# A change to a kernel

A Trainium2 kernel in raw Bass. Each change is traced through the code before it is run; then its result is given, and at the end why.

## The inputs

From the reference program:

~~~python
kernel_name = 'mk_seq_preln_d1_jaxref_r8_e30e4d'
~~~

The reference program's inputs, by name, type and shape:

~~~text
L0_attn_resid_stream: float32 [4, 1024, 128]
L0_attn_attn_mask: int32 [2, 256]
L0_attn_W_q: float32 [16, 128, 64]
L0_attn_W_k: float32 [16, 128, 64]
L0_attn_W_v: float32 [16, 128, 64]
L0_attn_W_o: float32 [16, 64, 128]
L0_attn_b_q: float32 [16, 64]
L0_attn_b_k: float32 [16, 64]
L0_attn_b_v: float32 [16, 64]
L0_attn_b_o: float32 [128]
L0_attn_ln_w: float32 [128]
L0_attn_ln_b: float32 [128]
L0_ffn_enc_W: float32 [128, 256]
L0_ffn_enc_b: float32 [256]
L0_ffn_s2c_W: float32 [256, 64]
L0_ffn_s2c_b: float32 [64]
L0_ffn_rW1: float32 [64, 64]
L0_ffn_rb1: float32 [64]
L0_ffn_rW2: float32 [64, 8]
L0_ffn_rb2: float32 [8]
L0_ffn_We1: float32 [8, 64, 128]
L0_ffn_be1: float32 [8, 128]
L0_ffn_We2: float32 [8, 128, 64]
L0_ffn_be2: float32 [8, 64]
L0_ffn_c2s_W: float32 [64, 256]
L0_ffn_c2s_b: float32 [256]
L0_ffn_dec_W: float32 [256, 128]
L0_ffn_dec_b: float32 [128]
L0_ffn_ln_g: float32 [128]
L0_ffn_ln_b: float32 [128]
~~~

## The kernel

This version passes the check below. Parts that the changes do not touch are left out, as marked.

~~~python
from contextlib import ExitStack
import numpy as np
import concourse.bass as bass
from concourse import mybir
F32 = mybir.dt.float32
F32R = mybir.dt.float32r
ACT = mybir.ActivationFunctionType
ALU = mybir.AluOpType
AXIS_X = mybir.AxisListType.X
P = 128
B, S, D = 4, 1024, 128
NH, DH = 16, 64
HP = NH // 2
STEPS = B * HP
QT = S // P
UNITS = 2 * QT
NT = B * S // P
CH = 512
NC = B * S // CH
TC = CH // P
# ... lines 21 to 23 left out
TR = 32
EPS = 1e-5
GSTEPS = 14
DMA = 16
SPREADS = 2
BIG = 3.0e38
RING = 4
def build_program(nc, a, out):
    with ExitStack() as ctx:
        def sb(name, shape, dt=F32):
            return ctx.enter_context(nc.sbuf_tensor(name, shape, dt))
        def sem(name):
            return ctx.enter_context(nc.semaphore(name))
        X = sb("X", [P, NT, D])
# ... lines 38 to 44 left out
        BV = sb("BV", [P, NH * DH])
        BVT = sb("BVT", [P, HP])
        BO = sb("BO", [P, D])
        BQK = sb("BQK", [P, NH])
        BQKS = sb("BQKS", [P, 2])
        QKSCALE = sb("QKSCALE", [P, 1])
        LNW = sb("LNW", [P, 1])
        LNB = sb("LNB", [P, 1])
        EPST = sb("EPST", [P, 1])
        EPS4 = sb("EPS4", [P, 1])
        WQK, XTB = sb("WQK", [P, 2, P]), sb("XTB", [P, S])
        XW = sb("XW", [P, S])
        WF = sb("WF", [P, S + 2 * P], F32R)
        RAW = sb("RAW", [P, 4, CH])
        QS = sb("QS", [P, 2, S], F32R)
        KHP, KLP = (sb(name, [P, 2, 2, S], F32R) for name in ("KHP", "KLP"))
        KH, KL = ([x[:, i] for i in range(2)] for x in (KHP, KLP))
        V = sb("V", [P, QT, P])
        VR = sb("VR", [P, P // TR, QT, P])
        SSB = [sb(f"SSB{i}", [P, S]) for i in range(2)]
        PRS = sb("PRS", [P, 2 * (1 + 2 + 3 + 4) * P])
        PRL = [sb(f"PRL{i}", [P, S]) for i in range(RING)]
# ... lines 67 to 70 left out
        RSB = sb("RSB", [P, 2, CH])
        OT = sb("OT", [P, CH])
        PTZ = sb("PTZ", [P, QT * 9 * P + 2 * CH + P])
        ZN = [PTZ[:, QT * 9 * P + i * CH:QT * 9 * P + (i + 1) * CH] for i in range(2)]
        def exps_of(n):
            w = (n // 2 + 1) * P
            if n >= UNITS // 2:
                return PRL[n % RING][:, 0:w]
# ... lines 79 to 81 left out
        def turned_of(n):
            t, h = n // 2, n % 2
            w = (t + 1) * P
            r = t if h == 0 else QT - 1 - t
            c0 = r * 9 * P + h * (r + 1) * P
            return PTZ[:, c0:c0 + w]
        def turned_block(h, kt, j, rows):
            key = slice(kt * P + j * TR, kt * P + (j + 1) * TR)
            step = (9 + h) * P
            tiles = PTZ[rows, h * P:h * P + QT * step].rearrange("p (r c) -> p r c", c=step)
# ... lines 92 to 102 stand in the diff
        DECW = XW[:, 512:768].rearrange("p (m d) -> p m d", m=HB)
        C2SW = XW[:, 768:1024]
        wv = WV[:, :, :].rearrange("p h e -> p (h e)")
# ... lines 106 to 111 left out
        ENCB, S2CB, RB1 = BV[:, 0:2], BV[:, 2:3], BV[:, 3:4]
        RW2, RB2, BE1 = BV[:, 8:16], BV[:, 16:24], BV[:, 24:32]
        C2SB, BE2 = BV[:, 32:34], BV[:, 64:128]
        WE1 = WF[:, 0:S].rearrange("p (e h) -> p e h", e=E)
        RW1 = WF[:, S:S + P]
        BE2H, BE2L = WF[:, S + P:S + P + M], WF[:, S + P + M:S + 2 * P]
        SPREAD = KL[0][:, 0, :].rearrange("p (e m) -> p e m", e=E)
        GSTACK = KL[0][:, 1, P:P + CH]
        HIGH = KL[0][:, 0, :]
        HIGH1 = KL[0][:, 1, 0:P]
        ONES = BV[:, 128:256]
        FST = BV[:, 256:256 + 6 * NT].rearrange("p (t c) -> p t c", c=6)
        FMV = BV[:, 448:448 + 2 * NT].rearrange("p (t c) -> p t c", c=2)
        FSD, FRS = BV[:, 512:512 + NT], BV[:, 544:544 + NT]
        CH_ = [KH[0][:, i, 0:CH] for i in range(2)]
        CL_ = [KH[0][:, i, CH:S] for i in range(2)]
        tiled = lambda f: f.rearrange("p (t d) -> p t d", d=P)
        YF, YT = tiled(RAW[:, 0, :]), RAW[:, 1, :]
        ET = [RAW[:, 2 + i, :] for i in range(2)]
        C32, T1 = (V[:, i * TC:(i + 1) * TC, :].rearrange("p t d -> p (t d)") for i in range(2))
        GP = tiled(PRS[:, 0:CH])
        small = lambda i, n=TC * E: PRS[:, CH + i:CH + i + n]
# ... lines 134 to 137 left out
        GR, EQ = (PRS[:, 2 * CH + 256 * i:2 * CH + 256 * i + TC * E * E].rearrange("p (t e f) -> p t e f", e=E, f=E) for i in range(2))
        F = [PTZ[:, i * CH:(i + 1) * CH] for i in range(12)]
        H, GH, O, SMT = F[0:2], F[2:6], F[6], F[7:9]
        DT, DD = tiled(F[10]), tiled(F[11])
        NRM, PRO, OUT = tiled(SSB[0][:, 0:CH]), tiled(SSB[0][:, CH:S]), tiled(SSB[1][:, 0:CH])
        ST2, MV2, SD2, RS2 = (sb("ST2", [P, TC, 6]), sb("MV2", [P, TC, 2]), sb("SD2", [P, TC]), sb("RS2", [P, TC]))
        SP_ = [ctx.enter_context(nc.psum_tensor(f"SPS{i}", [P, S], F32)) for i in range(2)]
# ... lines 145 to 151 stand in the diff
        x_loaded = [sem(f"x_loaded{b}") for b in range(B)]
        scale_set = sem("scale_set")
        mask_step = sem("mask_step")
# ... lines 155 to 161 stand in the diff
        x_staged = [sem(f"x_staged{c}") for c in range(2)]
        keys_spread = [sem(f"keys_spread{c}") for c in range(2)]
        qk_filled = sem("qk_filled"); qk_evac = sem("qk_evac")
        v_filled = sem("v_filled"); v_evac = sem("v_evac")
        q_rounded = sem("q_rounded"); k_rounded = sem("k_rounded"); q_split = sem("q_split"); k_split = sem("k_split")
        s_filled = sem("s_filled"); s_masked = sem("s_masked"); exp_done = sem("exp_done")
# ... lines 168 to 171 left out
        bias_filled = sem("bias_filled"); bias_ready = sem("bias_ready")
# ... lines 173 to 201 left out
        NORM_TILES = (slice(0, QT), slice(QT, NT))
# ... lines 203 to 213 left out
        def stage_x(sp, it, c):
            part = bass.ds(((it // HP) % B) * S + c * CH, CH)
            sp.wait_ge(v_filled, it * 2 + c - 1)
            sp.nop(nofuse=True)
            sp.dma_start(XTB[:, c * CH:(c + 1) * CH], xt_dram[:, part]).then_inc(x_staged[c], DMA)
        def stage(sp, it):
            pair = it % HP
            if not (isinstance(it, int) and it == 0):
                sp.wait_ge(qk_evac, it * 4)
                sp.nop(nofuse=True)
            sp.dma_start(WQK[:, :, 0:DH], a["W_q"][bass.ds(pair * 2, 2), :, :].rearrange("h d e -> d h e")).then_inc(staged, DMA)
            sp.dma_start(WQK[:, :, DH:P], a["W_k"][bass.ds(pair * 2, 2), :, :].rearrange("h d e -> d h e")).then_inc(staged, DMA)
            if not (isinstance(it, int) and it == 0):
                sp.dma_start(BQKS[:, :], BQK[:, bass.ds(pair * 2, 2)]).then_inc(staged, DMA)
        def spread(sp, it, par, c):
            part = slice(c * CH, (c + 1) * CH)
            sp.wait_ge(k_split, it * 4 + 2 * c + 2)
            for x in (KH[par], KL[par]):
                sp.dma_start(x[0:DH, :, part].bitcast(F32), x[DH:P, :, part].bitcast(F32)).then_inc(keys_spread[c], DMA)
        def store_v(sp, it, par):
            sp.wait_ge(v_evac, it * 2 + 2)
            sp.dma_start(v_dram[par], V[:, :, :].rearrange("p t c -> p (t c)")).then_inc(v_stored[par], DMA)
        def spread_v(sp, it, half, par, c):
            sp.wait_ge(v_stored[par], (half + 1) * DMA)
            sp.nop(nofuse=True)
            if not (isinstance(it, int) and it == 0):
                sp.wait_ge(pv_done, (it - 1) * QT + (c + 1) * TC)
# ... lines 241 to 244 left out
        def spread_sums(sp, it):
# ... lines 246 to 249 left out
            for h in range(2):
                sp.dma_start(RSB[h * DH:(h + 1) * DH, :, :], rcp_dram[h].rearrange("g r c -> g (r c)").partition_broadcast(DH)).then_inc(r_spread, DMA)
        @block.sync
        def _(sp):
            x_tiles = a["x"].rearrange("b (t p) d -> p (b t) d", p=P)
            def load_x(b):
                sp.dma_start(X[:, b * QT:(b + 1) * QT, :], x_tiles[:, b * QT:(b + 1) * QT, :]).then_inc(x_loaded[b], DMA)
# ... lines 257 to 259 left out
            sp.dma_start(BQK[0:DH, :], a["b_q"].rearrange("h e -> e h"), allow_slow_non_contiguous=True).then_inc(bqk_loaded, DMA)
            sp.dma_start(BQK[DH:P, :], a["b_k"].rearrange("h e -> e h"), allow_slow_non_contiguous=True).then_inc(bqk_loaded, DMA)
# ... lines 262 to 266 left out
            sp.dma_start(WO[:, :, :], a["W_o"].rearrange("(p h) e d -> (h e) p d", h=2)).then_inc(wo_loaded, DMA)
            sp.dma_start(BO[:, :], a["b_o"].partition_broadcast(P)).then_inc(wo_loaded, DMA)
            sp.dma_start(BVT[:, :], a["b_v"].rearrange("(p h) e -> (h e) p", h=2), allow_slow_non_contiguous=True).then_inc(wo_loaded, DMA)
# ... lines 270 to 287 stand in the diff
                    store_v(sp, 0, 0)
                else:
                    spread_sums(sp, it - 1)
                if last:
                    load_ffn()
                else:
                    stage(sp, it + 2)
# ... lines 295 to 311 stand in the diff
                for dst, src in [(WE1_RAW[r], a["We1"].rearrange("e m h -> m e h")) for r in (slice(0, M), slice(M, P))] + \
                        [(W2, a["We2"].rearrange("e h m -> h e m")), (DECW, a["dec_W"].rearrange("(m p) d -> p m d", p=P)),
                         (C2SW[0:M], a["c2s_W"]), (C2SW[M:P], a["c2s_W"]), (ENCW, a["enc_W"]),
# ... lines 315 to 330 left out
            spread_sums(sp, STEPS - 1)
# ... lines 332 to 336 left out
                store(c)
            sp.wait_ge(stored, NC * DMA)
        def split_q(gp, it, s):
# ... lines 340 to 350 stand in the diff
            h, c = s % 2, s // 2
# ... lines 352 to 360 stand in the diff
            gp.wait_ge(out_copied, it * 2 + g + 1)
            xs = X[:, bass.ds((it // HP) * QT + g * TC, TC), :]
            gp.tensor_tensor(xs, xs, OT[:, :].rearrange("p (t d) -> p t d", d=D), ALU.add).then_inc(out_evac, 1)
        @block.gpsimd
        def _(gp):
# ... lines 366 to 370 left out
            gp.affine_select(out=MASK[:, S - P:S], in_=MASK[:, S - P:S], compare_op=ALU.is_ge, fill=BIG,
# ... lines 372 to 374 left out
            gp.wait_ge(lower_set, 1)
            gp.affine_select(out=LOWER[:, :, :], in_=LOWER[:, :, :], compare_op=ALU.is_gt, fill=0.0,
                             base=0, pattern=[[1, E], [-1, E]], channel_multiplier=0).then_inc(lower_set, 1)
# ... lines 378 to 386 stand in the diff
                        gp.wait_ge(s_filled, it * UNITS)
                    for s in range(4):
                        split_k(gp, it + 1, 1 - par, s)
# ... lines 390 to 402 stand in the diff
                if not last:
                    for s in (2, 3):
                        split_q(gp, it + 1, s)
                    gp.wait_ge(q_split, it * 4 + 8)
# ... lines 407 to 412 stand in the diff
                gp.tensor_tensor(YF, X[:, bass.ds(c * TC, TC), :],
                                 FMV[:, bass.ds(c * TC, TC), 0:1].broadcast_to([P, TC, D]), ALU.subtract).then_inc(f_centred, 1)
                gp.wait_ge(f_centred, k + 1)
                gp.tensor_tensor(YF, YF, FRS[:, bass.ds(c * TC, TC)].unsqueeze(2).broadcast_to([P, TC, D]), ALU.mult).then_inc(f_y, 1)
            def finish(c):
                gp.wait_ge(g_y, c + 1)
                gp.tensor_tensor(PRO, NRM, LNG.unsqueeze(1).broadcast_to([P, TC, D]), ALU.mult).then_inc(nrm_free, 1)
                gp.wait_ge(nrm_free, c + 2)
                gp.tensor_tensor(OUT, PRO, LNBB.unsqueeze(1).broadcast_to([P, TC, D]), ALU.add).then_inc(f_shifted, 1)
                gp.wait_ge(f_shifted, c + 1)
                gp.tensor_tensor(OUT, OUT, X[:, bass.ds(c * TC, TC), :], ALU.add).then_inc(f_out, 1)
                gp.wait_ge(stored, (c + 1) * DMA)
            gp.wait_ge(f_weights, 1)
            gp.tensor_tensor(SPREAD[0:2 * LOW], IDENT[0:2 * LOW, 0:E].unsqueeze(2).broadcast_to([2 * LOW, E, P]),
                             IDENT[0:2 * LOW, LOW:LOW + E].unsqueeze(2).broadcast_to([2 * LOW, E, P]), ALU.add).then_inc(f_spread, 1)
# ... lines 428 to 430 left out
            add_out(gp, STEPS - 1, 0)
            add_out(gp, STEPS - 1, 1)
            gp.wait_ge(exp_done, STEPS * UNITS)
# ... lines 434 to 439 left out
                else:
                    finish(c - 1)
            each_chunk(gp, chunk)
# ... lines 443 to 451 stand in the diff
        def side(x, it):
            if isinstance(it, int):
                return x[:, it % 2]
# ... lines 455 to 457 left out
        def pe_qk(pe, it, s, bank):
            h, c = s % 2, s // 2
            pe.matmul(bank, WQK[:, h, :], XTB[:, c * CH:(c + 1) * CH], start=True, stop=True).then_inc(qk_filled, 1)
        def pe_v(pe, it, s, bank):
            for k in range(TC):
                t = s * TC + k
                last = pe.matmul(bank[:, k * P:(k + 1) * P], XTB[:, t * P:(t + 1) * P],
                                 WV[:, bass.ds((it % HP) * 2, 2), :].rearrange("p h e -> p (h e)"), start=True, stop=True)
            last.then_inc(v_filled, 1)
        def pe_scores(pe, it, n):
            t, h = n // 2, n % 2
            w = (t + 1) * P
            q, kh, kl = QS[:, h, t * P:(t + 1) * P], side(KHP, it)[:, h, :], side(KLP, it)[:, h, :]
            for c0 in range(0, w, CH):
                wc = max(min(CH, w - c0), 256)
                pe.matmul(SP_[n % 2][:, c0:c0 + wc], q, kh[:, c0:c0 + wc], start=True, stop=False)
                last = pe.matmul(SP_[n % 2][:, c0:c0 + wc], q, kl[:, c0:c0 + wc], start=False, stop=True)
            last.then_inc(s_filled, 1)
        def pe_values(pe, it, *blocks):
            for kt in blocks:
                if kt == 0:
                    pe.wait_ge(turned, it * UNITS + UNITS)
# ... lines 480 to 482 left out
                for j in range(P // TR):
                    for i in range(P // TR):
                        rows = slice(i * TR, (i + 1) * TR)
                        for h in range(2):
                            last = pe.matmul(ZB[h * DH:(h + 1) * DH, i, kt * TR:QT * TR], VR[rows, j, kt, h * DH:(h + 1) * DH],
                                             turned_block(h, kt, j, rows), start=(kt == 0 and j == 0),
                                             stop=(kt == QT - 1 and j == P // TR - 1))
                last.then_inc(pv_done, 1)
        def pe_out(pe, it, g, bank):
            pe.wait_ge(zn_done, it * 4 + 4)
            for i in range(TC):
                last = pe.matmul(bank[:, i * P:(i + 1) * P], ZN[g][:, i * P:(i + 1) * P],
                                 WO[:, bass.ds(it % HP, 1), :].rearrange("p o d -> p (o d)"), start=True, stop=True)
# ... lines 496 to 502 stand in the diff
        def pe_step(pe, it, first, last):
            def scores(*units):
                for n in units:
                    if n in (0, UNITS // 2):
                        c = n // (UNITS // 2)
                        pe.wait_ge(keys_spread[c], spread_count(it))
                        pe.wait_ge(q_split, it * 4 + 2 * c + 2)
                    wait(pe, s_masked, it * UNITS + n - 1)
                    pe_scores(pe, it, n)
            def qk(s):
                if last:
# ... lines 514 to 532 stand in the diff
            def values(*blocks):
                if first:
                    return
                if blocks[0] == 0:
                    if last:
                        pe.wait_ge(out_copied, it * 2 - 2)
                        pe.wait_ge(v_evac, it * 2 + 2)
                    else:
                        pe.wait_ge(qk_evac, it * 4 + 8)
                pe_values(pe, it - 1, *blocks)
            def out_of(g):
                if not first:
                    pe_out(pe, it - 1, g, TB[g])
# ... lines 546 to 564 stand in the diff
            scores(13)
            values(6, 7)
# ... lines 567 to 605 left out
        def pe_hidden(pe, c, par, e):
            wait(pe, f_relu, c * E + e - 1)
            pe.matmul(TB[e % 2][:, :], WE1[:, e, :], CH_[par], start=True, stop=False)
            pe.matmul(TB[e % 2][:, :], WE1[:, e, :], CL_[par], start=False, stop=True).then_inc(f_h, 1)
# ... lines 610 to 614 left out
        def pe_experts(pe, c, p):
# ... lines 616 to 618 left out
            for e in (2 * p, 2 * p + 1):
                last = pe.matmul(Z[(e % 2) * M:(e % 2 + 1) * M, :], W2[:, e, :], GH[e % 4], start=(p == 0), stop=(e == E - 1))
            if p == E // 2 - 1:
                for be2 in (BE2H, BE2L):
                    last = pe.matmul(Z[0:M, :], be2[0:2 * LOW], GSTACK[0:2 * LOW], start=False, stop=be2 is BE2L)
            last.then_inc(f_w2, 1)
        def pe_c2s(pe, c, m, bank=MB):
            if m == 0:
                pe.wait_ge(f_o, c + 1)
            elif bank is MB:
                pe.wait_ge(f_smt, c * 2 + 1)
            pe.matmul(bank[:, :], C2SW[:, m * P:(m + 1) * P], O, start=True, stop=True).then_inc(f_c2s, 1)
        def pe_decode(pe, c):
            pe.wait_ge(f_smt, c * 2 + 2)
            for k in range(TC):
                for m in range(HB):
                    last = pe.matmul(MB[:, k * P:(k + 1) * P], SMT[m][:, k * P:(k + 1) * P], DECW[:, m, :], start=(m == 0), stop=(m == HB - 1))
            last.then_inc(f_dec, 1)
        @block.tensor
        def _(pe):
            pe.wait_ge(pool_const, 1)
            turn_norm(pe, 0)
# ... lines 641 to 657 stand in the diff
            pe_step(pe, STEPS - 1, False, True)
            it = STEPS - 1
            pe.wait_ge(s_masked, STEPS * UNITS)
            pe.wait_ge(f_weights, 7)
            pe.matmul(GB[0][:, 0:D], ONES, DECW[:, 0, :], start=True, stop=False)
            pe.matmul(GB[0][:, 0:D], ONES, DECW[:, 1, :], start=False, stop=True)
            pe.matmul(GB[0][:, D:D + 8], S2CW[:, 0, :], ONES[:, 0:8], start=True, stop=False)
            pe.matmul(GB[0][:, D:D + 8], S2CW[:, 1, :], ONES[:, 0:8], start=False, stop=True).then_inc(f_sums, 1)
            pe_norm_turn(pe, 0)
            pe.wait_ge(out_copied, STEPS * 2 - 2)
# ... lines 668 to 676 left out
            pe_out(pe, it, 0, Z)
            pe_out(pe, it, 1, MB)
            pe.wait_ge(f_biases, 2)
            def chunk(c, par, first, last):
# ... lines 681 to 687 left out
                if first:
                    pe.wait_ge(f_spread, 1)
                    pe.wait_ge(out_copied, STEPS * 2)
# ... lines 691 to 720 left out
            each_chunk(pe, chunk)
            pe_c2s(pe, NC - 1, 0)
# ... lines 723 to 731 stand in the diff
            v.transpose(turned_of(n), exps_of(n)).then_inc(turned, 1)
        def dve_reciprocal(v, it, par):
            v.wait_ge(exp_done, it * UNITS + UNITS)
            sums = RCP[:, :, :].rearrange("p g (t s) -> p g t s", t=TC)[:, :, :, 0:2]
            v.reciprocal(sums, L[:, par * UNITS:(par + 1) * UNITS].rearrange("p (g t h) -> p g t h", g=2, h=2)).then_inc(rcp_done, 1)
            v.wait_ge(rcp_done, it + 2)
            v.transpose(RT[:, :, :].rearrange("p g c -> p (g c)"), RCP[:, :, :].rearrange("p g c -> p (g c)")).then_inc(rcp_turned, 1)
        def dve_zn(v, it, k):
            g, banks = k % 2, slice(2 - k // 2 * 2, 4 - k // 2 * 2)
            v.wait_ge(pv_done, it * QT + QT)
            v.wait_ge(r_spread, it * (2 * DMA) + 2 * DMA)
            v.nop(nofuse=True)
            v.tensor_tensor(ZN[g].rearrange("p (t i r) -> p i t r", i=P // TR, r=TR)[:, banks],
                            ZB[:, banks, g * P:(g + 1) * P].rearrange("p i (t r) -> p i t r", r=TR),
                            RSB[:, g, :].rearrange("p (i t r) -> p i t r", t=TC, r=TR)[:, banks], ALU.mult).then_inc(zn_done, 1)
        def dve_bias(v):
            v.wait_ge(bias_filled, 1)
            v.tensor_tensor(BO[:, :], BO[:, :], TB[0][:, 0:D], ALU.add).then_inc(bias_ready, 1)
        def dve_prepare(v, n):
            if n == 0:
                v.wait_ge(f_high, 2)
                v.tensor_tensor(WF[M:P, 0:S], XTB[M:P, :], HIGH[M:P].bitcast(F32), ALU.subtract).then_inc(f_weights, 1)
            if n == 1:
                v.wait_ge(f_high, 4)
                v.tensor_tensor(RW1[M:P], RW1_RAW[M:P], HIGH1[M:P].bitcast(F32), ALU.subtract).then_inc(f_weights, 1)
                v.tensor_copy(BE2H[0:2 * LOW], BE2[0:2 * LOW]).then_inc(f_high, 1)
                v.wait_ge(f_high, 5)
                v.tensor_tensor(BE2L[0:2 * LOW], BE2[0:2 * LOW], BE2H[0:2 * LOW].bitcast(F32), ALU.subtract).then_inc(f_weights, 1)
                for w in (ENCB, C2SB, S2CW, DECW):
                    v.tensor_scalar(w, w, 0.5, None, ALU.mult).then_inc(f_weights, 1)
        def dve_biases(v):
            v.wait_ge(f_sums, 1)
            v.tensor_tensor(DECB, DECB, GB[0][:, 0:D], ALU.add).then_inc(f_biases, 1)
            v.tensor_tensor(S2CB, S2CB, GB[0][:, D:D + 1], ALU.add).then_inc(f_biases, 1)
        def f_norm_stats(v, tiles):
            for t in tiles:
                v.bn_stats(FST[:, t, :], X[:, t, :]).then_inc(f_stats, 1)
            for t in tiles:
                v.wait_ge(f_stats, t + 1)
                v.bn_aggr(FMV[:, t, :], FST[:, t, :]).then_inc(f_aggr, 1)
        def f_norm_scale(v, i):
            v.wait_ge(f_sd, i + 1)
            v.reciprocal(FRS[:, FNORM[i]], FSD[:, FNORM[i]]).then_inc(f_rs, 1)
        def dve_mask(v, it, par, n):
            w = (n // 2 + 1) * P
            v.wait_ge(s_filled, it * UNITS + n + 1)
            wait(v, exp_done, it * UNITS + n - 1)
# ... lines 779 to 784 stand in the diff
            def turn(*units):
                for n in units:
# ... lines 787 to 790 left out
            def stats(n):
                if last:
                    if n == 1:
                        v.wait_ge(out_evac, (STEPS - HP) * 2 + 1)
# ... lines 795 to 797 left out
                    dve_reciprocal(v, it - 1, 1 - par)
            def zn(k):
# ... lines 800 to 816 stand in the diff
            stats(2)
            turn(0, 1)
            stats(3)
            mask(7)
            mask(8)
            turn(2, 3)
            stats(4)
            mask(9)
            mask(10)
            turn(4, 5)
            stats(5)
            mask(11)
            turn(6, 7)
            mask(12)
# ... lines 831 to 850 left out
        def gates_1(v, c):
            v.wait_ge(f_lg, c + 1)
            s = c * GSTEPS
            v.tensor_tensor(LG, per(A1[:, 0:TC * E]), RB2.unsqueeze(1).broadcast_to([P, TC, E]), ALU.add).then_inc(gate_step, 1)
# ... lines 855 to 857 left out
            v.tensor_tensor(LM, LG, MX.unsqueeze(2).broadcast_to([P, TC, E]), ALU.subtract).then_inc(gate_step, 1)
        def gates_2(v, c, beside):
# ... lines 860 to 863 left out
            def step(op, n):
                op.then_inc(gate_step, 1)
                if n in beside:
                    beside[n]()
                v.wait_ge(gate_step, s + n)
# ... lines 869 to 881 left out
            v.tensor_tensor(twice(GP), G1.unsqueeze(2).broadcast_to([P, TC, 2, E]),
                            RG.unsqueeze(2).unsqueeze(3).broadcast_to([P, TC, 2, E]), ALU.mult).then_inc(f_gates, 1)
        def dve_gates_low(v, c):
            low = slice(LOW, 2 * LOW)
            v.wait_ge(f_ghigh, c + 1)
            v.tensor_tensor(GSTACK[low], GB[0][low], GSTACK[low].bitcast(F32), ALU.subtract).then_inc(f_glow, 1)
        def dve_low(v, c, par):
            v.wait_ge(f_c32, c * 2 + 2)
            v.tensor_tensor(CL_[par], C32, CH_[par].bitcast(F32), ALU.subtract).then_inc(f_cl, 1)
        def dve_gate(v, c, e):
# ... lines 892 to 894 left out
            v.tensor_tensor(GH[e % 4], H[e % 2], GB[e % 2], ALU.mult).then_inc(f_gh, 1)
        def dve_decoded(v, c):
            v.wait_ge(f_dec, c + 1)
            v.tensor_tensor(DD, tiled(MB[:, :]), DECB.unsqueeze(1).broadcast_to([P, TC, D]), ALU.add).then_inc(f_d, 1)
        def dve_out_stats(v, c):
            v.wait_ge(f_dt, c + 1)
            for k in range(TC):
                v.bn_stats(ST2[:, k, :], DT[:, k, :]).then_inc(g_stats, 1)
            for k in range(TC):
                v.wait_ge(g_stats, c * TC + k + 1)
                v.nop(nofuse=True)
                v.bn_aggr(MV2[:, k, :], ST2[:, k, :]).then_inc(g_aggr, 1)
        def dve_out_norm(v, c):
            v.wait_ge(g_sd, c + 1)
            v.reciprocal(RS2[:, :], SD2[:, :]).then_inc(g_rs, 1)
            v.wait_ge(g_rs, c + 1)
            v.wait_ge(nrm_free, c + 1)
            for k in range(TC):
                last = v.tensor_scalar(NRM[:, k, :], DT[:, k, :], MV2[:, k, 0:1], RS2[:, k:k + 1], ALU.subtract, ALU.mult)
            last.then_inc(g_y, 1)
        @block.vector
        def _(v):
            v.memset(QKSCALE[0:DH, :], -(DH ** -0.5)).then_inc(scale_set, 1)
            v.memset(QKSCALE[DH:P, :], 1.0).then_inc(scale_set, 1)
# ... lines 919 to 962 stand in the diff
                dve_turn(v, it, n)
            dve_reciprocal(v, it, 1)
# ... lines 965 to 971 left out
            def chunk(c, par, first, last):
# ... lines 973 to 981 left out
                if first:
                    v.wait_ge(out_evac, STEPS * 2 + 1)
# ... lines 984 to 1000 left out
        def norm_out(act, b):
            for r in range(2):
                act.wait_ge(xt_turned, 2 * b + r + 1)
                act.activation(XST[b][:, r * CH:(r + 1) * CH], NB[b][r], ACT.Identity,
                               bias=LNB[:, 0:1], scale=LNW[:, 0:1]).then_inc(xt_ready, 1)
        def act_qk(act, it, s, bias, bank):
            h, c = s % 2, s // 2
            act.wait_ge(qk_filled, it * 4 + s + 1)
            if not (isinstance(it, int) and it == 0):
                act.wait_ge(q_split, (it - 1) * 4 + s + 1)
                act.wait_ge(k_split, (it - 1) * 4 + s + 1)
                act.nop(nofuse=True)
            act.activation(RAW[:, s, :], bank, ACT.Identity, bias=bias[:, h:h + 1], scale=QKSCALE[:, 0:1]).then_inc(qk_evac, 1)
        def weight_halves(act, r):
            act.wait_ge(f_loaded, FFN_LOADS * DMA)
            raw, high, stack = ((XTB[:, :], HIGH, WF[:, 0:S]), (RW1_RAW, HIGH1, RW1))[r // 2]
            if r % 2 == 0:
                act.activation(high, raw, ACT.Copy).then_inc(f_high, 1)
            else:
                act.activation(stack[0:M], raw[0:M], ACT.Copy).then_inc(f_high, 1)
        def f_deviations(act, i):
            act.wait_ge(f_aggr, FNORM[i].stop)
            act.activation(FSD[:, FNORM[i]], FMV[:, FNORM[i], 1], ACT.Sqrt, bias=EPST[:, 0:1]).then_inc(f_sd, 1)
        def act_exp(act, it, par, n):
            w = (n // 2 + 1) * P
            col = par * UNITS + n
            act.wait_ge(s_masked, it * UNITS + n + 1)
            wait(act, turned, it * UNITS + (n + 1 - RING if n >= UNITS // 2 + RING else n + 1 + RING - UNITS if n >= UNITS // 2 else n + 1 - UNITS))
            act.activation(exps_of(n), SSB[n % 2][:, 0:w], ACT.Exp, bias=NM[:, col:col + 1], scale=-1.0,
                           accum_out=L[:, col:col + 1]).then_inc(exp_done, 1)
        def act_v(act, it, s, bank):
            act.wait_ge(v_filled, it * 2 + s + 1)
            act.activation(V[:, s * TC:(s + 1) * TC, :], bank.rearrange("p (t d) -> p t d", d=P), ACT.Copy).then_inc(v_evac, 1)
# ... lines 1034 to 1037 left out
        def act_step(act, it, half, par, first, last):
            def exps_to(n0, n1):
                for n in range(n0, n1):
                    act_exp(act, it, par, n)
            def qk(s):
                if not last:
                    act_qk(act, it + 1, s, BQKS, ZB[:, (s + 2) % 4, :])
            def out_of(g):
                if not first:
                    act_out(act, it - 1, g, TB[g])
            def v_of(s):
                if not last:
                    if s == 0:
                        act.wait_ge(v_stored[par], (half + 1) * DMA)
                    act_v(act, it + 1, s, ZB[:, 2 + s, :])
# ... lines 1053 to 1069 stand in the diff
            v_of(0)
            if last:
                weight_halves(act, 3)
            exps_to(13, 14)
# ... lines 1074 to 1077 left out
            exps_to(14, 15)
            out_of(1)
            exps_to(15, 16)
        @block.scalar
        def _(act):
            act.wait_ge(scale_set, 4)
            act.activation(NSD2[:, 0:1], EPST[:, 0:1], ACT.Sqrt).then_inc(ln_sd, 1)
            def norm_deviations(i, t):
                act.wait_ge(ln_aggr, t.stop)
                act.activation(NSD[:, t], NMV[:, t, 1], ACT.Sqrt, bias=EPST[:, 0:1]).then_inc(ln_sd, 1)
                act.wait_ge(ln_step, i * 5 + 3)
                act.activation(NSD2[:, t], NVAR[:, t], ACT.Sqrt, bias=EPST[:, 0:1]).then_inc(ln_sd, 1)
            norm_deviations(0, NORM_TILES[0])
            act.wait_ge(ln_loaded, 2 * DMA)
# ... lines 1092 to 1108 stand in the diff
            def turn_of(k):
                act.wait_ge(f_turned, k + 1)
                act.activation(YT, A0, ACT.Copy).then_inc(f_yt, 1)
            def encoded(c):
                for m, bank in ((0, A1), (1, A0)):
                    act.wait_ge(f_enc, c * 2 + m + 1)
                    act.activation(ET[m], bank, ACT.Tanh, bias=ENCB[:, m:m + 1], scale=0.5).then_inc(f_et, 1)
            def cont(c, par):
                act.wait_ge(f_s2c, c + 1)
                wait(act, f_cl, c)
                act.activation(C32, A1, ACT.Identity, bias=S2CB).then_inc(f_c32, 1)
                act.activation(CH_[par], A1, ACT.Identity, bias=S2CB).then_inc(f_c32, 1)
            def routed(c):
                act.wait_ge(f_r1, c + 1)
                act.activation(T1, A0, ACT.Tanh, bias=RB1).then_inc(f_t1, 1)
# ... lines 1124 to 1129 left out
            def hidden(c, e):
                act.wait_ge(f_h, c * E + e + 1)
                wait(act, f_gh, c * E + e - 1)
                act.activation(H[e % 2], TB[e % 2][:, :], ACT.Relu, bias=BE1[:, e:e + 1]).then_inc(f_relu, 1)
            def experts(c):
                act.wait_ge(f_w2, c * 4 + 4)
                act.activation(O, Z[:, :], ACT.Copy).then_inc(f_o, 1)
            def out_hidden(c, m, bank=MB):
                act.wait_ge(f_c2s, c * 2 + m + 1)
                act.activation(SMT[m], bank[:, :], ACT.Tanh, bias=C2SB[:, m:m + 1], scale=0.5).then_inc(f_smt, 1)
            def decoded(c):
                act.wait_ge(f_d, c + 1)
                act.activation(DT, DD, ACT.Tanh, scale=0.5).then_inc(f_dt, 1)
            def out_deviation(c):
                act.wait_ge(g_aggr, (c + 1) * TC)
                act.activation(SD2[:, :], MV2[:, :, 1], ACT.Sqrt, bias=EPS4[:, 0:1]).then_inc(g_sd, 1)
# ... lines 1146 to 1212 left out
~~~

## The check

Each version is built for the chip and then run in the instruction-level simulator with its race detector on. The run must end, and the outputs must be finite and agree with the reference within bounds. A version can fail by a data race, a semaphore race, a deadlock, NaN or inf, wrong values, a read of memory that it has not written, or a refusal by the build. The simulator fills memory that was never written with NaN and refuses most reads of bytes that still belong to an earlier tile. The race detector takes semaphore waits and drains, with what follows from them, as order. Queue order serves between TensorE's matmuls and transposes, except in the row-tile case below; on another engine it does not order a compute instruction's write after an earlier compute instruction's read, whatever the distance. It also counts as data races, when nothing orders them, two engines on one PSUM bank and 32-partition quadrant, reads included; two matmuls from different row tiles of one tiling mode into one bank and quadrant; and two Pool instructions in which different Q7 cores both read or both write the same 16 partitions, the cores being counted from each operand's start partition. A wait on an engine's compute instruction covers its earlier compute instructions. Most reads of SBUF or PSUM bytes last written under another tensor's name are refused, padding included.

## Change 1, to the kernel above

~~~diff
--- before.py
+++ after.py
@@ -92,11 +92,11 @@
             if h == 0:
                 return tiles[:, kt:QT, key]
             return tiles[:, 0:QT - kt, key][:, ::-1, :]
-        NST = PRL[3][:, 0:6 * NT].rearrange("p (t c) -> p t c", c=6)
-        NMV = PRL[3][:, 6 * NT:8 * NT].rearrange("p (t c) -> p t c", c=2)
-        NSD, NRS, NVAR, NSD2, NRS2, NSCALE = (PRL[3][:, (8 + i) * NT:(9 + i) * NT] for i in range(6))
-        NY = [t[:, :].rearrange("p (t d) -> p t d", d=D) for t in (SSB[0], SSB[1], SSB[0], PRL[2])]
-        XST = [XTB[:, :]] + [PTZ[:, i * S:(i + 1) * S] for i in range(B - 1)]
+        NST = BV[:, 0:6 * NT].rearrange("p (t c) -> p t c", c=6)
+        NMV = BV[:, 6 * NT:8 * NT].rearrange("p (t c) -> p t c", c=2)
+        NSD, NRS, NVAR, NSD2, NRS2, NSCALE = (BV[:, (8 + i) * NT:(9 + i) * NT] for i in range(6))
+        NY = [t.rearrange("p (t d) -> p t d", d=D) for t in (SSB[0][:, :], XW[:, :], PRL[3][:, :], RSB[:, :, :].rearrange("p g c -> p (g c)"))]
+        XST = [XTB[:, :], turned_of(UNITS - 2), turned_of(UNITS - 1), PTZ[:, QT * 9 * P:QT * 9 * P + 2 * CH]]
         LOWER = sb("LOWER", [P, E, E])
         WE1_RAW = XTB[:, :].rearrange("p (e h) -> p e h", e=E)
         W2 = XW[:, 0:E * M].rearrange("p (e m) -> p e m", e=E)
@@ -145,7 +145,8 @@
         ZB = ctx.enter_context(nc.psum_tensor("ZB", [P, P // TR, CH], F32))
         TB, Z, MB = [ZB[:, 0, :], ZB[:, 1, :]], ZB[:, 2, :], ZB[:, 3, :]
         NB = [(SP_[0][:, 0:CH], SP_[0][:, CH:S]), (SP_[1][:, 0:CH], SP_[1][:, CH:S])]
-        NB += [NB[0], (TB[0], TB[1])]
+        NB = [NB[0], (TB[0], TB[1]), (Z, MB), (TB[0], TB[1])]
+        QKB = [MB, Z, SP_[1][:, 0:CH], SP_[1][:, CH:S]]
         GB = [SP_[0][:, 0:CH], SP_[0][:, CH:S]]
         A0, A1 = SP_[1][:, 0:CH], SP_[1][:, CH:S]
         wv_loaded = sem("wv_loaded"); wo_loaded = sem("wo_loaded"); bqk_loaded = sem("bqk_loaded")
@@ -155,7 +156,7 @@
         pool_const = sem("pool_const")
         ln_loaded = sem("ln_loaded")
         ln_stats = sem("ln_stats"); ln_aggr = sem("ln_aggr"); ln_sd = sem("ln_sd"); ln_step = sem("ln_step")
-        ln_y = sem("ln_y")
+        ln_y = sem("ln_y"); ln_centred = sem("ln_centred"); ln_y3 = sem("ln_y3")
         xt_turned = sem("xt_turned"); xt_ready = sem("xt_ready"); bo_added = sem("bo_added")
         xt_stored = [sem(f"xt_stored{b}") for b in range(B)]
         staged = sem("staged")
@@ -270,18 +271,11 @@
             def store_xt(b):
                 sp.wait_ge(xt_ready, 2 * b + 2)
                 sp.dma_start(xt_dram[:, b * S:(b + 1) * S], XST[b]).then_inc(xt_stored[b], DMA)
-            store_xt(0)
-            sp.wait_ge(xt_stored[0], DMA)
+            spread(sp, 0, 0, 0)
             sp.wait_ge(pool_const, 3)
             stage(sp, 1)
-            for c in range(2):
-                spread(sp, 0, 0, c)
-            for c in range(2):
-                stage_x(sp, 1, c)
-            for b in range(1, B):
-                store_xt(b)
-            for b in range(1, B):
-                sp.wait_ge(xt_stored[b], DMA)
+            spread(sp, 0, 0, 1)
+            store_xt(0)
             def body(it, half, par, first, last):
                 nhalf = half + 1 if par else half
                 if first:
@@ -295,17 +289,24 @@
                     spread(sp, it + 1, 1 - par, 0)
                     spread(sp, it + 1, 1 - par, 1)
                 spread_v(sp, it, half, par, 0)
+                if first:
+                    for b in range(1, B):
+                        store_xt(b)
+                    sp.wait_ge(xt_stored[0], DMA)
                 if not last:
                     stage_x(sp, it + 2, 0)
                     stage_x(sp, it + 2, 1)
                 spread_v(sp, it, half, par, 1)
                 if not last:
                     store_v(sp, it + 1, 1 - par)
+                if first:
+                    for b in range(1, B):
+                        sp.wait_ge(xt_stored[b], DMA)
             def load_ffn():
                 sp.wait_ge(v_filled, STEPS * 2)
                 sp.wait_ge(staged, staged_count(STEPS))
                 for c in range(2):
-                    sp.wait_ge(x_staged[c], STEPS * DMA)
+                    sp.wait_ge(x_staged[c], (STEPS - 1) * DMA)
                 sp.wait_ge(zeroed, 1)
                 col = lambda x: x.rearrange("(o p) -> p o", o=1)
                 n = 0
@@ -340,11 +341,11 @@
             h, c = s % 2, s // 2
             part = slice(c * CH, (c + 1) * CH)
             q, high = RAW[0:DH, s, :], QS[0:DH, h, part]
+            gp.wait_ge(qk_evac, it * 4 + s + 1)
             if not (isinstance(it, int) and it == 0):
-                gp.wait_ge(qk_evac, it * 4 + s + 1)
                 gp.wait_ge(s_filled, (it - 1) * UNITS + UNITS // 2 + c * (UNITS // 2))
-                gp.nop(nofuse=True)
-                gp.tensor_copy(high, q).then_inc(q_rounded, 1)
+            gp.nop(nofuse=True)
+            gp.tensor_copy(high, q).then_inc(q_rounded, 1)
             gp.wait_ge(q_rounded, it * 4 + s + 1)
             gp.tensor_tensor(QS[DH:P, h, part], q, high.bitcast(F32), ALU.subtract).then_inc(q_split, 1)
         def split_k(gp, it, par, s):
@@ -352,9 +353,8 @@
             part = slice(c * CH, (c + 1) * CH)
             k, high = RAW[DH:P, s, :], KH[par][DH:P, h, part]
             gp.wait_ge(qk_evac, it * 4 + s + 1)
-            if not (isinstance(it, int) and it == 0):
-                gp.nop(nofuse=True)
-                gp.tensor_copy(high, k).then_inc(k_rounded, 1)
+            gp.nop(nofuse=True)
+            gp.tensor_copy(high, k).then_inc(k_rounded, 1)
             gp.wait_ge(k_rounded, it * 4 + s + 1)
             gp.tensor_tensor(KL[par][DH:P, h, part], k, high.bitcast(F32), ALU.subtract).then_inc(k_split, 1)
         def add_out(gp, it, g):
@@ -378,9 +378,20 @@
             gp.wait_ge(bqk_loaded, 2 * DMA)
             gp.wait_ge(scale_set, 4)
             gp.tensor_scalar(BQK[:, :], BQK[:, :], QKSCALE[:, 0:1], None, ALU.mult).then_inc(pool_const, 1)
-            for s in range(4):
+            for s in (0, 1):
+                split_q(gp, 0, s)
+            gp.wait_ge(k_split, 2)
+            for s in (2, 3):
                 split_k(gp, 0, 0, s)
+            for s in (2, 3):
                 split_q(gp, 0, s)
+            gp.wait_ge(x_loaded[B - 1], DMA)
+            gp.wait_ge(ln_step, 10)
+            t = slice((B - 1) * QT, B * QT)
+            gp.tensor_tensor(NY[B - 1], X[:, t, :], NMV[:, t, 0:1].broadcast_to([P, QT, D]), ALU.subtract).then_inc(ln_centred, 1)
+            gp.wait_ge(ln_centred, 1)
+            gp.tensor_tensor(NY[B - 1], NY[B - 1], NSCALE[:, t].unsqueeze(2).broadcast_to([P, QT, D]), ALU.mult).then_inc(ln_y3, 1)
+            gp.wait_ge(q_split, 4)
             def body(it, half, par, first, last):
                 if not last:
                     if not first:
@@ -390,13 +401,6 @@
                     for s in (0, 1):
                         split_q(gp, it + 1, s)
                     gp.wait_ge(q_split, it * 4 + 6)
-                if first:
-                    gp.wait_ge(bias_ready, 1)
-                    for b in range(B):
-                        gp.wait_ge(ln_y, 2 * b + 2)
-                        gp.tensor_tensor(X[:, b * QT:(b + 1) * QT, :], X[:, b * QT:(b + 1) * QT, :],
-                                         BO[:, :].unsqueeze(1).broadcast_to([P, QT, D]), ALU.add).then_inc(bo_added, 1)
-                    gp.wait_ge(bo_added, B)
                 if not first:
                     add_out(gp, it - 1, 0)
                     gp.wait_ge(out_evac, it * 2)
@@ -407,6 +411,16 @@
                 if not first:
                     add_out(gp, it - 1, 1)
                     gp.wait_ge(out_evac, it * 2 + 1)
+                if first:
+                    gp.wait_ge(bias_ready, 1)
+                    for b in range(B):
+                        if b < B - 1:
+                            gp.wait_ge(ln_y, 2 * b + 2)
+                        else:
+                            gp.wait_ge(ln_y3, 1)
+                        gp.tensor_tensor(X[:, b * QT:(b + 1) * QT, :], X[:, b * QT:(b + 1) * QT, :],
+                                         BO[:, :].unsqueeze(1).broadcast_to([P, QT, D]), ALU.add).then_inc(bo_added, 1)
+                    gp.wait_ge(bo_added, B)
             each_step(gp, body)
             def norm_in(c, k):
                 wait(gp, f_turned, k)
@@ -443,9 +457,10 @@
             finish(NC - 1)
         def turn_norm(pe, b):
             for r in range(2):
-                pe.wait_ge(ln_y, 2 * b + r + 1)
-                if b == 2:
-                    pe.wait_ge(xt_ready, r + 1)
+                if b < B - 1:
+                    pe.wait_ge(ln_y, 2 * b + r + 1)
+                else:
+                    pe.wait_ge(ln_y3, 1)
                 for k in range(TC):
                     last = pe.transpose(NB[b][r][:, k * P:(k + 1) * P], NY[b][:, r * TC + k, :], IDENT[:, :])
                 last.then_inc(xt_turned, 1)
@@ -496,7 +511,7 @@
             last.then_inc(out_filled, 1)
         def pe_bias(pe):
             pe.wait_ge(wo_loaded, 3 * DMA)
-            pe.wait_ge(qk_evac, 8)
+            pe.wait_ge(xt_ready, 2 * B)
             for p in range(HP):
                 last = pe.matmul(TB[0][:, 0:D], BVT[:, p:p + 1].broadcast_to([P, P]), WO[:, p, :], start=(p == 0), stop=(p == HP - 1))
             last.then_inc(bias_filled, 1)
@@ -514,19 +529,21 @@
                     return
                 if s == 0:
                     pe.wait_ge(staged, staged_count(it + 1))
-                    pe.wait_ge(x_staged[0], (it + 1) * DMA)
+                    if not first:
+                        pe.wait_ge(x_staged[0], it * DMA)
                     pe.wait_ge(v_evac, it * 2 + 2)
                 if s == 2:
-                    pe.wait_ge(x_staged[1], (it + 1) * DMA)
+                    if not first:
+                        pe.wait_ge(x_staged[1], it * DMA)
                     wait(pe, out_copied, it * 2 - 2)
                     if first:
-                        pe.wait_ge(xt_ready, 2 * B)
+                        pe.wait_ge(v_evac, 2)
                 pe_qk(pe, it + 1, s, ZB[:, (s + 2) % 4, :])
             def v_of(s):
                 if last:
                     return
                 if first:
-                    pe.wait_ge(qk_evac, 8)
+                    pe.wait_ge(xt_ready, 6)
                 else:
                     pe.wait_ge(zn_done, it * 4 - 2)
                 pe_v(pe, it + 1, s, ZB[:, 2 + s, :])
@@ -546,19 +563,24 @@
             scores(0)
             qk(0)
             qk(1)
-            if first:
-                pe.wait_ge(v_evac, 2)
-                turn_norm(pe, B - 1)
             qk(2)
             scores(1)
             qk(3)
             scores(2, 3, 4)
             values(0)
             scores(5, 6)
+            if first:
+                pe.wait_ge(qk_evac, 8)
+                turn_norm(pe, 1)
             values(1)
             scores(7, 8)
+            if first:
+                turn_norm(pe, 2)
             values(2)
             scores(9, 10)
+            if first:
+                pe.wait_ge(xt_ready, 4)
+                turn_norm(pe, 3)
             values(3)
             scores(11, 12)
             values(4, 5)
@@ -641,17 +663,11 @@
             pe.wait_ge(staged, staged_count(0))
             for s in range(4):
                 pe.wait_ge(xt_ready, 1 + s // 2)
-                if s >= 2:
-                    pe.wait_ge(k_rounded, s - 1)
-                pe_qk(pe, 0, s, (MB, Z)[s % 2])
-            turn_norm(pe, 1)
-            turn_norm(pe, 2)
+                pe_qk(pe, 0, s, QKB[s])
             pe.wait_ge(wv_loaded, DMA)
             pe_v(pe, 0, 0, TB[0])
             pe_v(pe, 0, 1, TB[1])
             pe.wait_ge(qk_evac, 4)
-            pe.wait_ge(k_rounded, 4)
-            pe.wait_ge(xt_ready, 2 * B - 2)
             pe_step(pe, 0, True, False)
             with pe.Fori(0, STEPS - 2) as j:
                 pe_step(pe, j + 1, False, False)
@@ -723,9 +739,6 @@
             pe_c2s(pe, NC - 1, 1, A0)
             pe_decode(pe, NC - 1)
         def dve_turn(v, it, n, after=False):
-            if isinstance(it, int) and it == 0 and n == 0:
-                for b in range(1, B):
-                    v.wait_ge(xt_stored[b], DMA)
             v.wait_ge(exp_done, it * UNITS + n + 1)
             if n % 2 == 0 and after:
                 v.wait_ge(pv_done, (it - 1) * QT + n // 2 + 1)
@@ -779,6 +792,30 @@
             v.nop(nofuse=True)
             v.tensor_tensor_reduce(out=SSB[n % 2][:, 0:w], in0=SP_[n % 2][:, 0:w], in1=MASK[:, S - w:S], scale=1.0, scalar=BIG,
                                    op0=ALU.add, op1=ALU.min, accum_out=NM[:, par * UNITS + n:par * UNITS + n + 1]).then_inc(s_masked, 1)
+        def norm_stats(v, b):
+            v.wait_ge(x_loaded[b], DMA)
+            for k in range(b * QT, (b + 1) * QT):
+                v.bn_stats(NST[:, k, :], X[:, k, :]).then_inc(ln_stats, 1)
+            for k in range(b * QT, (b + 1) * QT):
+                v.wait_ge(ln_stats, k + 1)
+                v.bn_aggr(NMV[:, k, :], NST[:, k, :]).then_inc(ln_aggr, 1)
+        def norm_scale(v, i, t):
+            def step(op, n):
+                op.then_inc(ln_step, 1)
+                v.wait_ge(ln_step, i * 5 + n)
+            v.wait_ge(ln_sd, 2 * i + 2)
+            step(v.reciprocal(NRS[:, t], NSD[:, t]), 1)
+            step(v.tensor_tensor(NVAR[:, t], NMV[:, t, 1], NRS[:, t], ALU.mult), 2)
+            v.tensor_tensor(NVAR[:, t], NVAR[:, t], NRS[:, t], ALU.mult).then_inc(ln_step, 1)
+            v.wait_ge(ln_sd, 2 * i + 3)
+            step(v.reciprocal(NRS2[:, t], NSD2[:, t]), 4)
+            step(v.tensor_tensor(NSCALE[:, t], NRS[:, t], NRS2[:, t], ALU.mult), 5)
+        def norm_apply(v, b):
+            for k in range(QT):
+                t = b * QT + k
+                op = v.tensor_scalar(NY[b][:, k, :], X[:, t, :], NMV[:, t, 0:1], NSCALE[:, t:t + 1], ALU.subtract, ALU.mult)
+                if k % TC == TC - 1:
+                    op.then_inc(ln_y, 1)
         def dve_step(v, it, half, par, first, last):
             def mask(n):
                 dve_mask(v, it, par, n)
@@ -800,17 +837,24 @@
                 if not first:
                     dve_zn(v, it - 1, k)
             mask(0)
+            if first:
+                mask(1)
+                norm_scale(v, 1, NORM_TILES[1])
+                norm_apply(v, 1)
             if last:
                 v.memset(BV[:, 0:P], 0.0).then_inc(zeroed, 1)
                 v.memset(ONES, 1.0).then_inc(zeroed, 1)
             turn_back(13)
             turn_back(14)
-            mask(1)
+            if not first:
+                mask(1)
             mask(2)
             turn_back(15)
             back()
             mask(3)
             mask(4)
+            if first:
+                norm_apply(v, 2)
             stats(1)
             mask(5)
             mask(6)
@@ -919,44 +963,24 @@
             v.memset(EPST[:, :], EPS).then_inc(scale_set, 1)
             v.memset(EPS4[:, :], 4 * EPS).then_inc(scale_set, 1)
             v.memset(RCP[:, :, :], 1.0).then_inc(rcp_done, 1)
-            def norm_stats(b):
-                v.wait_ge(x_loaded[b], DMA)
-                for k in range(b * QT, (b + 1) * QT):
-                    v.bn_stats(NST[:, k, :], X[:, k, :]).then_inc(ln_stats, 1)
-                for k in range(b * QT, (b + 1) * QT):
-                    v.wait_ge(ln_stats, k + 1)
-                    v.bn_aggr(NMV[:, k, :], NST[:, k, :]).then_inc(ln_aggr, 1)
-            def norm_scale(i, t):
-                def step(op, n):
-                    op.then_inc(ln_step, 1)
-                    v.wait_ge(ln_step, i * 5 + n)
-                v.wait_ge(ln_sd, 2 * i + 2)
-                step(v.reciprocal(NRS[:, t], NSD[:, t]), 1)
-                step(v.tensor_tensor(NVAR[:, t], NMV[:, t, 1], NRS[:, t], ALU.mult), 2)
-                v.tensor_tensor(NVAR[:, t], NVAR[:, t], NRS[:, t], ALU.mult).then_inc(ln_step, 1)
-                v.wait_ge(ln_sd, 2 * i + 3)
-                step(v.reciprocal(NRS2[:, t], NSD2[:, t]), 4)
-                step(v.tensor_tensor(NSCALE[:, t], NRS[:, t], NRS2[:, t], ALU.mult), 5)
-            def norm_apply(b):
-                if b == 2:
-                    v.wait_ge(xt_turned, 2)
-                for k in range(QT):
-                    t = b * QT + k
-                    op = v.tensor_scalar(NY[b][:, k, :], X[:, t, :], NMV[:, t, 0:1], NSCALE[:, t:t + 1], ALU.subtract, ALU.mult)
-                    if k % TC == TC - 1:
-                        op.then_inc(ln_y, 1)
-            norm_stats(0)
-            norm_scale(0, NORM_TILES[0])
-            norm_apply(0)
-            for b in range(1, B):
-                norm_stats(b)
-            norm_scale(1, NORM_TILES[1])
-            norm_apply(1)
-            norm_apply(2)
-            norm_apply(3)
+            norm_stats(v, 0)
+            norm_scale(v, 0, NORM_TILES[0])
+            norm_apply(v, 0)
+            norm_stats(v, 1)
+            for s in range(2):
+                k, high = RAW[DH:P, s, :], KH[0][DH:P, s, 0:CH]
+                v.wait_ge(qk_evac, s + 1)
+                v.tensor_copy(high, k).then_inc(k_rounded, 1)
+                v.wait_ge(k_rounded, s + 1)
+                v.tensor_tensor(KL[0][DH:P, s, 0:CH], k, high.bitcast(F32), ALU.subtract).then_inc(k_split, 1)
+            norm_stats(v, 2)
+            norm_stats(v, 3)
             v.wait_ge(pool_const, 2)
             def body(it, half, par, first, last):
                 dve_step(v, it, half, par, first, last)
+                if first:
+                    for b in range(1, B):
+                        v.wait_ge(xt_stored[b], DMA)
             each_step(v, body)
             it = STEPS - 1
             for n in range(UNITS - 3, UNITS):
@@ -1053,17 +1077,22 @@
             qk(0)
             exps_to(0, 1)
             qk(1)
-            if first:
-                norm_out(act, B - 1)
             qk(2)
             qk(3)
-            exps_to(1, 9)
+            exps_to(1, 7)
+            if first:
+                norm_out(act, 1)
+            exps_to(7, 9)
+            if first:
+                norm_out(act, 2)
             if last:
                 weight_halves(act, 0)
             exps_to(9, 10)
             if last:
                 weight_halves(act, 1)
             exps_to(10, 11)
+            if first:
+                norm_out(act, 3)
             if last:
                 weight_halves(act, 2)
             exps_to(11, 13)
@@ -1092,17 +1121,10 @@
             norm_out(act, 0)
             act.wait_ge(pool_const, 3)
             for s in range(4):
-                act_qk(act, 0, s, BQK, (MB, Z)[s % 2])
-                part = slice(s // 2 * CH, (s // 2 + 1) * CH)
-                for rows, x, rounded in ((slice(0, DH), QS, q_rounded), (slice(DH, P), KH[0], k_rounded)):
-                    act.activation(x[rows, s % 2, part], (MB, Z)[s % 2][rows, :], ACT.Identity,
-                                   bias=BQK[rows, s % 2:s % 2 + 1], scale=QKSCALE[rows, 0:1]).then_inc(rounded, 1)
-                if s == 1:
-                    norm_deviations(1, NORM_TILES[1])
-            norm_out(act, 1)
-            norm_out(act, 2)
+                act_qk(act, 0, s, BQK, QKB[s])
             act_v(act, 0, 0, TB[0])
             act_v(act, 0, 1, TB[1])
+            norm_deviations(1, NORM_TILES[1])
             def body(it, half, par, first, last):
                 act_step(act, it, half, par, first, last)
             each_step(act, body)
~~~

### Trace

1. Hunks in order.
- Norm statistics move to `BV[:, 0:448]`. `NY` becomes SSB[0], XW, PRL[3], RSB. `XST[1..3]` become `turned_of(14)`, `turned_of(15)` and the ZN area.
- `NB[1..3]` become (TB0,TB1), (Z,MB), (TB0,TB1). New `QKB = [MB, Z, SP_[1] halves]`.
- New semaphores `ln_centred`, `ln_y3`.
- SP prologue: spread 0, stage 1, spread 1, `store_xt(0)`. `stage_x(1)` is gone. Stores 1..3 move into the first body. `x_staged` counts drop by one.
- Pool: rounding copies at it 0, new split order, norm of batch 3, BO add moved later.
- PE: `turn_norm` 1..3 move into step 0. Waits change in `pe_bias`, `qk`, `v_of` and the prologue.
- DVE: splits keys 0 and 1, `norm_scale(1)` and `norm_apply` 1, 2 inside step 0, `xt_stored` waits after step 0.
- ACT: one evacuation per qk bank, `norm_deviations(1)` after `act_v`, `norm_out` 1..3 inside step 0.

2. XST addresses. `turned_of(14)`: t=7, h=0, r=7, c0=8064, columns 8064:9088. `turned_of(15)`: r=0, c0=128, columns 128:1152. XST[3] is 9216:10240. Each is 1024 wide. Do turns of step 0 hit them? Odd unit n starts at (r·9+r+1)·128 with r=7−t: n=1 gives 9088:9216, n=13 gives 1408:2304. Unit 0 covers 0:128. The slots are disjoint. Units 14 and 15 are turned through `turn_back` at it 1, and `dve_zn` first runs at it 1, both behind the new `v.wait_ge(xt_stored[b], DMA)`. That wait closes the overwrite.

3. Prologue PSUM, pe_qk. The four banks MB, Z, SP_[1] low and high are distinct, so the removed `k_rounded` waits guard no reuse. ACT is the only reader. `scores(0)` writes SP_[0] and `scores(1)` writes SP_[1], behind `pe.wait_ge(qk_evac, 4)`, which also covers `norm_out(0)` as an earlier ACT instruction. `pe_v(0,·)` into TB0/TB1 has no earlier user. `qk(0)` waits `v_evac >= 2`, so qk(2), qk(3) into TB0/TB1 follow `act_v`.

4. `k_rounded`. DVE increments it for s=0 and s=1. Pool's `split_k(0,0,2)` sits behind `gp.wait_ge(k_split, 2)`, which only the two DVE subtracts can meet, so values 3 and 4 come from Pool afterwards. `k_split` runs 1, 2 on DVE and 3, 4 on Pool, matching `spread` waits 2 and 4. DVE operands RAW, KH and KL all start at partition 64, one quadrant for both inputs.

5. `q_rounded` at it 0 is Pool only: split_q 0, 1, later 2, 3 give 1..4. Can a Pool k access overlap a q access on the same cores? The k splits for s=2,3 (start partition 64) follow `wait k_split 2` but no wait on `q_split`. Split_q(0,1)'s subtract reads partitions 0..63 from start 0 and writes `QS[64:128]` from start 64. Split_k(2)'s copy reads RAW[64:128] and writes KH[64:128], both counted from start 64. Counting cores from each operand's start, core 0 writes partitions 64..79 in both, and the reads cover different partitions. Next, split_k(3)'s subtract (reads and writes 64..127) against split_q(2)'s copy (reads and writes 0..63): disjoint partitions. No pair has different cores on the same 16 partitions.

6. The new full-width Pool op. `tensor_tensor(NY[3], X, NMV...)` starts at partition 0 with 128 partitions, so partitions 64..79 are written by core 4 and read by core 4. Its Pool neighbour is split_q(0,3)'s subtract:
`gp.tensor_tensor(QS[DH:P, h, part], q, high...).then_inc(q_split, 1)`
This writes partitions 64..79 with core 0, counted from start 64. That is the stated Pool conflict unless an order exists. Between them stand `gp.wait_ge(x_loaded[B - 1], DMA)` and `gp.wait_ge(ln_step, 10)`. The direct wait `gp.wait_ge(q_split, 4)` comes only after both new ops.

7. Does `ln_step >= 10` imply `q_split >= 4`? Value 10 comes from `norm_scale(v, 1, ...)`, placed after `mask(0)` and `mask(1)` of step 0. `mask(1)` waits `s_filled >= 2`. On PE, `scores(1)` comes after `qk(0)`, `qk(1)`, `qk(2)`. Scores(0) waits `q_split >= 2` only. The qk waits are `staged`, `v_evac 2` and `out_copied`, with no q_split. `norm_scale` also waits `ln_sd` 4 and 5, from `norm_deviations(1)` in the ACT prologue, which waits `ln_aggr 32` and `ln_step 8`. ACT has not yet run `act_qk(1, s)` with its `q_split >= s+1` waits. `mask(1)` waits `exp_done >= 0`. `staged_count(1)` covers `stage(sp,1)`, after `spread(0,0,0)` (`k_split 2`), `pool_const 3` and `qk_evac 4`. No chain reaches `q_split 4`, nor `q_split 3`.

8. Split_k(3)'s subtract reads partitions 64..127 from start 64. Split_q(2) and (3) wait `q_rounded` 3 and 4 on later Pool copies, and a wait covers earlier Pool instructions, so split_k(3) is ordered. Only the last subtract, the one raising `q_split` to 4, stays uncovered; the wait on `q_rounded 4` covers split_q(2). That subtract and the centring op both write partitions 64..127 from different cores. The Trainium skill (GPSIMD Engine Reference) states that consecutive Pool instructions are no barrier between the Q7 cores. Elapsed time gives the detector no order.

9. Does the other side close? `wait q_split 4` after the norm orders the body's split_k against the earlier subtract. The mult op (`ln_y3`) is not awaited before the first body: split_k(1,1,0) waits `qk_evac 5`, then copies RAW[64:128] from start 64 while the mult reads and writes partitions 64..127 with cores 4..7. `qk_evac 5` comes from `act_qk(1,0)`, which waits `q_split 1`, `k_split 1` and `qk_filled 5`; none follow `ln_y3`. This is a second unordered pair of the same kind. The printed body lines show no wait for `ln_y3` at first.

10. Remaining PSUM reuse. `turn_norm(1)` into TB waits `qk_evac 8`, which also frees Z and MB for `turn_norm(2)`. `turn_norm(3)` waits `xt_ready 4`. `v_of` waits `xt_ready 6`, `pe_bias` waits 8. All closed.

11. Deadlock check. DVE `norm_scale(1)` needs `ln_sd 5`. ACT's prologue gives it after `ln_step 8`, which DVE reaches after `mask(1)`. `s_filled 2` needs only `v_evac 2`, issued before `norm_deviations(1)`. `mask(1)` needs no exp. PE qk(2), qk(3) wait for no ACT evacuation. No cycle appears.

12. `x_staged`. Bodies it=0..30 stage it+2, 31 DMAs per half, matching `(STEPS - 1) * DMA`. PE at it 1 waits 16 for the body 0 stage. `stage_x(2)` waits `v_filled` 3 and 4, after `wait xt_stored[0]`, which orders both the DRAM read and the XTB overwrite. PRL[3] as NY[2] is read by `turn_norm(2)`, before `scores(9,10)`; exp 11 follows `s_masked 12`, hence those transposes. RSB is overwritten at it 1; that ordering rests on left-out `spread_sums` lines.

13. Weighing. No build refusal, hang or unwritten read was found. The first fault met is on Pool in the prologue: split_q(0,3)'s subtract writing `QS[64:128]` against the 128-partition centring op on RSB, with `wait_ge(q_split, 4)` placed after instead of before. It is unordered on every schedule. The mult against the first body's split_k follows. The forecast is a data race under the Q7-core rule.

Verdict before the run: it fails with a data race (chance of passing: 17 in 100).

### Result

The version failed with a data race.

~~~text
RaceCondition: Serialization hazard (Pool instruction with Q7 core 0 writing SBUF partitions 64-79 then Pool instruction with Q7 core 4 writing SBUF partitions 64-79): the earlier instruction is Pool instruction #25 and engine Pool is only synchronized with Pool instructions through #24 when the current instruction issues; two Q7 cores both reading, or both writing, the same 16 SBUF partitions at the same time can corrupt data and hang the Pool engine (seen on trn2 hardware). Make the Pool engine wait for the earlier instruction's completion before it issues the current one.
Earlier instruction:
I-444 :  PL TensorTensor wait:S[q_rounded]>=4 out=[dt.float32r@QS_set+132608:[[2048, 64], [1, 512]]] in=[dt.float32@RAW_set+1536:[[2048, 64], [1, 512]], dt.float32@QS_set+1536:[[2048, 64], [1, 512]]] op=AluOpType.subtract  update:S[q_split]++1
Current instruction:
I-447 :  PL TensorTensor wait:S[ln_step]>=10 out=[dt.float32@RSB_set:[[1024, 128], [1, 1024]]] in=[dt.float32@X_set+3072:[[4096, 128], [1, 1024]], dt.float32@BV_set+240:[[1024, 128], [2, 8], [0, 128]]] op=AluOpType.subtract  update:S[ln_centred]++1
~~~

## Trying a fix

Steps 6 to 8 found this fault: instruction #25 (I-444) is `split_q(gp, 0, 3)`'s subtract, core 0, and I-447 is the centring on core 4. `ln_step` 10 leaves I-444 uncovered. `q_split` 4 must precede centring; step 9's second pair needs `ln_y3` 1 before the body.

~~~diff
--- before.py
+++ after.py
@@ -386,4 +386,5 @@
             for s in (2, 3):
                 split_q(gp, 0, s)
+            gp.wait_ge(q_split, 4)
             gp.wait_ge(x_loaded[B - 1], DMA)
             gp.wait_ge(ln_step, 10)
@@ -392,5 +393,5 @@
             gp.wait_ge(ln_centred, 1)
             gp.tensor_tensor(NY[B - 1], NY[B - 1], NSCALE[:, t].unsqueeze(2).broadcast_to([P, QT, D]), ALU.mult).then_inc(ln_y3, 1)
-            gp.wait_ge(q_split, 4)
+            gp.wait_ge(ln_y3, 1)
             def body(it, half, par, first, last):
                 if not last:
~~~

The moved wait completes the last subtract before the centring, and `ln_y3` 1 completes the multiply before the body's key split. Both counts come from earlier Pool instructions, so neither wait adds a dependency on another engine. The old wait is not needed again, because `q_split` 4 now precedes everything after it. The remaining risk is a fault hidden behind the first, most likely in the reuse of `BV`, `RSB` or `TB[0]`, where some ordering rests on left-out lines. Chance of passing: 77 in 100.

The patched version failed with a semaphore race.

~~~text
SemaphoreRace: SP (I-91) increments semaphore 129:keys_spread1 from 32 to 48 and is not ordered after PE (I-947)'s wait for it >= 32, which can be met by SP (I-76) (incremented it to 16), SP (I-77) (incremented it to 32) and also by SP (I-77) (incremented it to 32) and this update: on hardware the wait may pass after either.
~~~

### A second try, on top of the first

The first try's cause was right: the Pool hazard is gone and another fault that it hid now shows. `spread(sp, 0, 0, 1)` raises `keys_spread1` to 16 and 32 (I-76, I-77). PE waits for 32 (I-947) before `scores` unit 8 of step 0. I-91, the first DMA of `spread(sp, 1, 1, 1)`, adds 16. Its way there passes `qk_evac` 8 and `k_split` 8, and neither needs unit 8 or I-77's completion. The change removed the prologue waits on `xt_stored`, whose DMAs SP issued after I-77; those waits likely supplied the order. It is enough that SP sees 32 before it issues I-91. A wait before the body supplies exactly the counted increments. `keys_spread0` needs none: PE's wait for it precedes the `pe_qk` calls behind `qk_evac` 8.

~~~diff
--- before.py
+++ after.py
@@ -277,4 +277,5 @@
             spread(sp, 0, 0, 1)
             store_xt(0)
+            sp.wait_ge(keys_spread[1], 2 * DMA)
             def body(it, half, par, first, last):
                 nhalf = half + 1 if par else half
~~~

The new wait puts both increments that PE counts before I-91, so 48 can no longer stand in for an unfinished DMA. It cannot deadlock: the two DMAs need only `k_split` 4, which the DVE and Pool prologues give without anything from SP's body. The later steps keep their order, as the change leaves their waits in place. A further hidden race remains possible, in the reuse of `TB[0]` or `RSB` around left-out lines. Chance of passing: 77 in 100.

The patched version passed the check.

The first run confirms the Pool cause and uncovers the race on `keys_spread1`. The second passes; the patched version was not run on a chip. The patch cures both faults. SP gives up starting its first body before these key DMAs land. No run tested the `ln_y3` wait alone. "prologue waits on `xt_stored`": `xt_stored[0]` came before the spreads. "need only `k_split` 4": the spread also stands behind `pool_const` 3 and `qk_evac` 4.

## Why change 1 failed

The Pool rule comes from the check: where different Q7 cores both read or both write the same 16 partitions, a wait or an explicit drain must order the two instructions. Before the change, the full-width BO add stood behind `gp.wait_ge(q_split, it * 4 + 6)`.

The message reports corruption and hangs on trn2. The Trainium skill (GPSIMD Engine Reference) says consecutive Pool instructions are no barrier.

The second fault falls under the semaphore rule. An increment that a wait did not count is safe when it is ordered after that wait or after the increments that the wait counted. The next step's key spread was ordered after neither. Before the change, SP waited for `xt_stored[1]` to `xt_stored[3]`, whose DMAs it issued after the first step's spreads, and it did so before its first body. A DMA's semaphore increment lands only after every earlier write from the same DMA engine, so these waits likely gave the order. SP's own wait for `keys_spread[1]` now gives it directly.

The trace in hindsight. The forecast of a data race was right, by the right cause. Step 6 named the pair, step 7 found no chain to `q_split 4`, and the message ("through #24") confirms step 8. The trace missed the second fault: step 4 matched the `k_split` counts of the spreads, but no step asked what orders the next increments of `keys_spread[1]` once the `xt_stored` waits leave the SP prologue.

Step 11 is false twice. "qk(2), qk(3) wait for no ACT evacuation": at first, `qk(2)` waits `v_evac >= 2`, raised by `act_v`. "`s_filled 2` needs only `v_evac 2`": it also needs `qk_evac 4`, `q_split 2`, `keys_spread[0]` and `staged`. Both ACT counts precede `norm_deviations(1)`, so no cycle results. Step 1 is also inexact: `turn_norm(pe, B - 1)` stood in step 0 before the change, so only `turn_norm` 1 and 2 move into it.

Steps 2 (`turn_back`), 10 (where `pe_bias` is called) and 12 (`spread_sums`) rested on left-out lines; the patched version leaves those places unchanged and passes. Step 9's pair was not reported; the patched version orders it.

To carry over. When a Pool instruction is added next to another whose operand starts at a different partition, count the Q7 cores from each operand's start. Where different cores both read or both write the same 16 partitions, check that a wait or an explicit drain before the later instruction covers the earlier one, directly or through what follows from it, on both sides of the insertion. When a wait is moved away, check also which later semaphore increments it had kept behind another engine's wait or behind the increments that this wait counts.
